# A change to a kernel

A Trainium2 kernel in Tile. Each change is traced through the code before it is run; then its result is given, and at the end why.

## The inputs

From the reference program:

~~~python
kernel_name = 'mk_conv_seq_d1_conv_nhwc128_f3ea0d'
~~~

The reference program's inputs, by name, type and shape:

~~~text
x: float32 [2, 256, 128, 128]
L0_conv_ln_t_w: float32 [128]
L0_conv_ln_t_b: float32 [128]
L0_conv_t_wi: float32 [384, 128]
L0_conv_t_bi: float32 [384]
L0_conv_t_wo: float32 [128, 128]
L0_conv_t_bo: float32 [128]
L0_conv_ln_f_w: float32 [128]
L0_conv_ln_f_b: float32 [128]
L0_conv_f_wi: float32 [384, 128]
L0_conv_f_bi: float32 [384]
L0_conv_f_wo: float32 [128, 128]
L0_conv_f_bo: float32 [128]
L0_conv_ln_n_w: float32 [128]
L0_conv_ln_n_b: float32 [128]
L0_conv_w1: float32 [512, 128]
L0_conv_b1: float32 [512]
L0_conv_w2: float32 [128, 512]
L0_conv_b2: float32 [128]
~~~

## The kernel

This version passes the check below.

~~~python
import math
from contextlib import ExitStack
from functools import partial
import concourse.bass as bass
import concourse.tile as tile
from concourse import mybir
from concourse.masks import make_identity
from concourse._compat import with_exitstack
F32 = mybir.dt.float32
BF16 = mybir.dt.bfloat16
I32 = mybir.dt.int32
AF = mybir.ActivationFunctionType
ALU = mybir.AluOpType
AX = mybir.AxisListType
PSUM = bass.MemoryType.PSUM
DRAM = bass.MemoryType.DRAM
P = 128
H = 4
D = 32
BAND = 16
EPS = 1e-5
NEG = -1e38
NT = 4
GA = 8
GB = 16
RUN = 32
SAFE = 30.0
LARGE = 1e20
EXP_SET = "natural_log_exp_and_others"
class Consts:
    pass
def load_constants(ctx, tc, x, t_wiT, t_woT, f_wiT, f_woT, w1T, w2T, cols, rows):
    nc = tc.nc
    B, T, FB, C = x.shape
    k = Consts()
    k.NI = w1T.shape[1] // P
    const = ctx.enter_context(tc.tile_pool(name="const", bufs=1))
    k.const = const
    k.cols = const.tile([P, 16], F32, name="cols_sb")
    nc.sync.dma_start(k.cols, cols)
    k.rows = const.tile([P, 3, C], F32, name="rows_sb")
    for i in range(3):
        nc.sync.dma_start(k.rows[:, i, :], rows[i : i + 1, :].partition_broadcast(P).squeeze(1))
    k.x0 = const.tile([P, NT, NT, C], F32, name="x0")
    for i in range(NT):
        f = i // (T // P) * NT
        nc.sync.dma_start(k.x0[rows_of(i)], BoundedPath.of_times(x[0], i, slice(f, f + NT)))
    def weight(src, n, name):
        t = const.tile([P, n], F32, name=name)
        nc.scalar.dma_start(t, src)
        return t
    k.wiT = (weight(t_wiT, 3 * C, "t_wiT_sb"), weight(f_wiT, 3 * C, "f_wiT_sb"))
    k.woT = (weight(t_woT, C, "t_woT_sb"), weight(f_woT, C, "f_woT_sb"))
    k.w1T = weight(w1T, k.NI * P, "w1T_sb")
    k.w2T = const.tile([P, k.NI, C], F32, name="w2T_sb")
    nc.scalar.dma_start(k.w2T, w2T.rearrange("(j p) c -> p j c", p=P))
    k.ident = const.tile([P, P], F32, name="ident")
    make_identity(nc, k.ident)
    k.mhalf = const.tile([P, NT], F32, name="mhalf")
    nc.vector.memset(k.mhalf, -0.5)
    dram = ctx.enter_context(tc.tile_pool(name="dram", bufs=1, space=DRAM))
    k.x1 = [dram.tile([T, FB, C], F32, name=f"x1_{b}") for b in range(B)]
    return k
def shifted_path(tc, k, x, out):
    nc = tc.nc
    B, T, FB, C = x.shape
    NI = k.NI
    NC_T = T // P
    scale = 1.0 / math.sqrt(D)
    with ExitStack() as ctx:
        gconst = ctx.enter_context(tc.tile_pool(name="gconst", bufs=1))
        xpool = ctx.enter_context(tc.tile_pool(name="gx", bufs=3))
        work = ctx.enter_context(tc.tile_pool(name="gwork", bufs=3))
        small = ctx.enter_context(tc.tile_pool(name="gsmall", bufs=6))
        ps_s = ctx.enter_context(tc.tile_pool(name="gps_s", bufs=2, space=PSUM))
        ps = ctx.enter_context(tc.tile_pool(name="gps", bufs=4, space=PSUM))
        ident_b = gconst.tile([P, P], BF16, name="ident_b")
        nc.vector.tensor_copy(ident_b, k.ident)
        mask_t = gconst.tile([P, 3, P], BF16, name="mask_t")
        nc.gpsimd.memset(mask_t, 0.0)
        for n in (0, 2):
            nc.gpsimd.affine_select(
                out=mask_t[:, n, :], in_=mask_t[:, n, :], compare_op=ALU.is_ge, fill=NEG, base=0,
                pattern=[[-1, P]], channel_multiplier=1,
            )
        mask_f = gconst.tile([P, NT, P], BF16, name="mask_f")
        nc.gpsimd.memset(mask_f, 0.0)
        for s in (1, -1):
            nc.gpsimd.affine_select(
                out=mask_f, in_=mask_f, compare_op=ALU.is_ge, fill=NEG, base=BAND,
                pattern=[[0, NT], [-s, P]], channel_multiplier=s,
            )
        bqs = []
        for i in (2, 7):
            t = gconst.tile([P, 1], F32, name=f"bqs{i}")
            nc.vector.tensor_scalar_mul(t, k.cols[:, i : i + 1], scale)
            bqs.append(t)
        def col(i):
            return k.cols[:, i : i + 1]
        def norm_transposed(src, w_col, b_col):
            stats = small.tile([P, NT, 6], F32, name="stats")
            mv = small.tile([P, NT, 2], F32, name="mv")
            for i in range(NT):
                nc.vector.bn_stats(stats[:, i, :], src(i))
                nc.vector.bn_aggr(mv[:, i, :], stats[:, i, :])
            rstd = small.tile([P, NT], F32, name="rstd")
            nc.gpsimd.tensor_scalar(rstd, mv[:, :, 1], EPS, None, ALU.add)
            nc.gpsimd.tensor_tensor(rstd, rstd, k.mhalf, ALU.pow)
            xh = work.tile([P, NT, C], F32, name="xh")
            xp = ps.tile([P, NT * P], F32, name="xp", tag="ps")
            for i in range(NT):
                nc.vector.tensor_scalar(
                    xh[:, i, :], src(i), mv[:, i, 0:1], rstd[:, i : i + 1], ALU.subtract, ALU.mult
                )
                nc.tensor.transpose(xp[:, i * P : (i + 1) * P], xh[:, i, :], k.ident)
            xnT = work.tile([P, NT * P], F32, name="xnT")
            nc.scalar.activation(xnT, xp, AF.Identity, bias=col(b_col), scale=col(w_col))
            return xnT
        def attention(src, dst, which, banks, mask, exp_after):
            c0 = 5 * which
            xnT = norm_transposed(src, c0, c0 + 1)
            wi, wo = k.wiT[which], k.woT[which]
            qp = ps.tile([P, NT * P], F32, name="qp", tag="ps")
            nc.tensor.matmul(qp, wi[:, 0:C], xnT, start=True, stop=True)
            qT = work.tile([P, NT * P], F32, name="qT")
            nc.scalar.activation(qT, qp, AF.Identity, bias=bqs[which], scale=scale)
            kp = ps.tile([P, NT * P], F32, name="kp", tag="ps")
            nc.tensor.matmul(kp, wi[:, C : 2 * C], xnT, start=True, stop=True)
            kT = work.tile([P, NT * P], F32, name="kT")
            nc.scalar.activation(kT, kp, AF.Identity, bias=col(c0 + 3), scale=1.0)
            vp = ps.tile([P, NT, C], F32, name="vp", tag="ps")
            for i in range(NT):
                nc.tensor.matmul(
                    vp[:, i], xnT[:, i * P : (i + 1) * P], wi[:, 2 * C : 3 * C], start=True, stop=True
                )
            v = work.tile([P, NT, C], F32, name="v")
            nc.vector.tensor_copy(v, vp)
            pT = {}
            for bi, (rows_, _) in enumerate(banks):
                nb = sum(len(ks) for _, _, ks in rows_)
                nr = len(rows_)
                for hp in range(H // 2):
                    sp = ps_s.tile([P, 2, 512], F32, name="sp")
                    for j in range(2):
                        nc.tensor.matmul(
                            sp[:, j, 0 : nb * P], ident_b, mask.rearrange("p a b -> p (a b)"),
                            start=True, stop=False,
                        )
                    for ri, (qi, n, ks) in enumerate(rows_):
                        for j in range(2):
                            r = slice((2 * hp + j) * D, (2 * hp + j + 1) * D)
                            nc.tensor.matmul(
                                sp[:, j, n * P : (n + len(ks)) * P],
                                qT[r, qi * P : (qi + 1) * P],
                                kT[r, ks[0] * P : (ks[-1] + 1) * P],
                                start=False, stop=(ri == nr - 1),
                            )
                    nmax = small.tile([P, 2, nr], F32, name="nmax")
                    if nr == nb:
                        nc.vector.tensor_reduce(
                            nmax, sp[:, :, 0 : nb * P].rearrange("p j (n k) -> p j n k", k=P),
                            AX.X, ALU.max, negate=True,
                        )
                    else:
                        for ri, (_, n, ks) in enumerate(rows_):
                            nc.vector.tensor_reduce(
                                nmax[:, :, ri : ri + 1], sp[:, :, n * P : (n + len(ks)) * P],
                                AX.X, ALU.max, negate=True,
                            )
                    p = work.tile([P, 2, nb * P], F32, name="p", tag="p")
                    rsum = small.tile([P, 2, nr], F32, name="rsum")
                    for j in range(2):
                        for ri, (_, n, ks) in enumerate(rows_):
                            e = nc.scalar.activation(
                                p[:, j, n * P : (n + len(ks)) * P],
                                sp[:, j, n * P : (n + len(ks)) * P],
                                AF.Exp, bias=nmax[:, j, ri : ri + 1], scale=1.0,
                                accum_out=rsum[:, j, ri : ri + 1],
                            )
                            order_act(e, exp_after)
                            last_exp[0] = e.ins
                    nc.vector.reciprocal(rsum, rsum)
                    if nr == nb:
                        pv = p.rearrange("p j (n k) -> p (j n) k", k=P)
                        nc.gpsimd.tensor_tensor(
                            pv, pv,
                            rsum.rearrange("p j n -> p (j n)").unsqueeze(2).to_broadcast([P, 2 * nb, P]),
                            ALU.mult,
                        )
                    else:
                        for ri, (_, n, ks) in enumerate(rows_):
                            pv = p[:, :, n * P : (n + len(ks)) * P]
                            nc.gpsimd.tensor_tensor(
                                pv, pv, rsum[:, :, ri : ri + 1].to_broadcast([P, 2, len(ks) * P]),
                                ALU.mult,
                            )
                    for j in range(2):
                        tp = ps.tile([P, 512], F32, name="tp", tag="ps")
                        for n in range(nb):
                            nc.tensor.transpose(
                                tp[:, n * P : (n + 1) * P], p[:, j, n * P : (n + 1) * P], k.ident
                            )
                        t = work.tile([P, nb * P], F32, name="pT", tag="pT", bufs=6)
                        if j == 0:
                            nc.vector.tensor_copy(t, tp[:, 0 : nb * P])
                        else:
                            nc.scalar.copy(t, tp[:, 0 : nb * P])
                        pT[bi, 2 * hp + j] = t
            op = ps.tile([P, NT * P], F32, name="op", tag="ps")
            for bi, (_, cols_) in enumerate(banks):
                for c, (ki, n, m, qi) in enumerate(cols_):
                    first = c == 0 or qi >= cols_[c - 1][3] + cols_[c - 1][2]
                    last = c == len(cols_) - 1 or cols_[c + 1][3] >= qi + m
                    for h in range(H):
                        r = slice(h * D, (h + 1) * D)
                        nc.tensor.matmul(
                            op[r, qi * P : (qi + m) * P], v[:, ki, r], pT[bi, h][:, n * P : (n + m) * P],
                            start=first, stop=last,
                        )
            oT = work.tile([P, NT * P], F32, name="oT")
            nc.scalar.activation(oT, op, AF.Identity, bias=col(c0 + 4), scale=1.0)
            yp = ps.tile([P, NT, C], F32, name="yp", tag="ps")
            for i in range(NT):
                nc.tensor.matmul(yp[:, i], oT[:, i * P : (i + 1) * P], wo, start=True, stop=True)
            nc.vector.tensor_tensor(dst, yp, dst, ALU.add)
        last_exp = [None]
        last_gelu = [None]
        def order_act(ins, after):
            if after is not None:
                tc.add_manual_dep(
                    ins.ins, after.name,
                    mybir.DependencyInfo(mybir.DependencyClass.NoSync, mybir.DependencyReason.DATA),
                    reason="activation tables",
                )
        seq_per = NT // NC_T
        banks_t = []
        for s in range(seq_per):
            a = s * NC_T
            banks_t.append(([(a, 0, [a]), (a + 1, 1, [a, a + 1])], [(a, 0, 2, a), (a + 1, 2, 1, a + 1)]))
        for b in range(B):
            xv = x[b].rearrange("(o p) f c -> p o f c", p=P)
            x1v = k.x1[b].rearrange("(o p) f c -> p o f c", p=P)
            for f0 in range(0, FB, GA):
                xt = xpool.tile([P, GA, NC_T, C], F32, name="xt", tag="x")
                for o in range(NC_T):
                    nc.sync.dma_start(xt[:, :, o, :], xv[:, o, f0 : f0 + GA, :])
                for g in range(0, GA, seq_per):
                    cur = xt[:, g : g + seq_per].rearrange("p f o c -> p (f o) c")
                    rd = work.tile([P, NT, C], F32, name="rd")
                    nc.gpsimd.tensor_tensor(
                        rd, cur, k.rows[:, 0:1, :].to_broadcast([P, NT, C]), ALU.add
                    )
                    attention(lambda i: cur[:, i, :], rd, 0, banks_t, mask_t, None)
                    for o in range(NC_T):
                        nc.sync.dma_start(
                            x1v[:, o, f0 + g : f0 + g + seq_per, :],
                            rd.rearrange("p (f o) c -> p f o c", o=NC_T)[:, :, o, :],
                        )
        banks_f = [([(i, i, [i]) for i in range(NT)], [(i, i, 1, i) for i in range(NT)])]
        for b in range(B):
            x1v = k.x1[b].rearrange("t f c -> f t c")
            outv = out[b].rearrange("t f c -> f t c")
            for t0 in range(0, T, GB):
                xt = xpool.tile([P, GB, C], F32, name="xb", tag="x")
                nc.sync.dma_start(xt, x1v[:, t0 : t0 + GB, :])
                x2 = xpool.tile([P, GB, C], F32, name="x2", tag="x2", bufs=2)
                nc.gpsimd.tensor_tensor(
                    x2, xt, k.rows[:, 1:2, :].to_broadcast([P, GB, C]), ALU.add
                )
                after = last_gelu[0]
                for g in range(0, GB, NT):
                    attention(
                        lambda i: xt[:, g + i, :], x2[:, g : g + NT, :], 1, banks_f, mask_f, after
                    )
                after = last_exp[0]
                for g in range(0, GB, NT):
                    cur = x2[:, g : g + NT, :]
                    xnT = norm_transposed(lambda i: cur[:, i, :], 10, 11)
                    hT = work.tile([P, NI, NT * P], F32, name="hT", bufs=2)
                    for j in range(NI):
                        hp_ = ps.tile([P, NT * P], F32, name="hp", tag="ps")
                        nc.tensor.matmul(hp_, k.w1T[:, j * P : (j + 1) * P], xnT, start=True, stop=True)
                        e = nc.scalar.activation(hT[:, j, :], hp_, AF.Gelu, bias=col(12 + j), scale=1.0)
                        order_act(e, after)
                        last_gelu[0] = e.ins
                    res = work.tile([P, NT, C], F32, name="res")
                    nc.gpsimd.tensor_tensor(
                        res, cur, k.rows[:, 2:3, :].to_broadcast([P, NT, C]), ALU.add
                    )
                    zp = ps.tile([P, NT, C], F32, name="zp", tag="ps")
                    for i in range(NT):
                        for j in range(NI):
                            nc.tensor.matmul(
                                zp[:, i], hT[:, j, i * P : (i + 1) * P], k.w2T[:, j, :],
                                start=(j == 0), stop=(j == NI - 1),
                            )
                    nc.vector.tensor_tensor(res, zp, res, ALU.add)
                    nc.sync.dma_start(outv[:, t0 + g : t0 + g + NT, :], res)
def fold(tc, k):
    nc = tc.nc
    const = k.const
    C = P
    scale = 1.0 / math.sqrt(D)
    tensor, vector, scalar = InOrder(tc, nc.tensor), InOrder(tc, nc.vector), InOrder(tc, nc.scalar)
    def col(i):
        return k.cols[:, i : i + 1]
    k.ones = const.tile([P, P], F32, name="ones")
    nc.vector.memset(k.ones, 1.0)
    k.wf, k.bq = [], []
    tests = const.tile([P, 6], F32, name="tests")
    with tc.tile_pool(name="foldp", bufs=2) as fp, tc.tile_pool(name="foldps", bufs=1, space=PSUM) as pp:
        scalar.preload_act_table_set(EXP_SET)
        bp = pp.tile([P, 2], F32, name="bp")
        for a in range(2):
            tensor.matmul(bp[:, a : a + 1], k.wiT[a][:, 0:C], col(5 * a + 1), start=True, stop=True)
        for a in range(2):
            c0 = 5 * a
            wf = const.tile([P, 3 * C], F32, name=f"wf{a}")
            vector.tensor_scalar(wf[:, 0:C], k.wiT[a][:, 0:C], col(c0), scale, ALU.mult, ALU.mult)
            vector.tensor_scalar(wf[:, C : 3 * C], k.wiT[a][:, C : 3 * C], col(c0), None, ALU.mult)
            bq = const.tile([P, 1], F32, name=f"bq{a}")
            vector.tensor_scalar(bq, bp[:, a : a + 1], col(c0 + 2), scale, ALU.add, ALU.mult)
            k.wf.append(wf)
            k.bq.append(bq)
        brs = []
        for a in range(2):
            brp = pp.tile([1, P], F32, name=f"brp{a}")
            tensor.matmul(brp, k.bq[a], k.ident, start=True, stop=True)
            br = fp.tile([1, P], F32, name="br")
            scalar.copy(br, brp)
            brs.append(br)
        for a in range(2):
            wf, wo = k.wf[a], k.woT[a]
            br = brs[a]
            gk = pp.tile([P, P], F32, name="gk", tag=f"gk{a}")
            tensor.matmul(gk, wf[:, C : 2 * C], wf[:, C : 2 * C], start=True, stop=True)
            gq = pp.tile([P, P], F32, name="gq", tag=f"gq{a}")
            tensor.matmul(gq, wf[:, 0:C], wf[:, 0:C], start=True, stop=False)
            tensor.matmul(gq, br, br, start=False, stop=True)
            gs = fp.tile([P, P], F32, name="gs")
            scalar.copy(gs, gk)
            vector.tensor_tensor(gs, gq, gs, ALU.mult)
            for h in range(H):
                r = rows_of(h)
                vector.tensor_reduce(tests[r, 3 * a : 3 * a + 1], gs[r, r], AX.X, ALU.add)
            for j, w in ((1, wf[:, 2 * C : 3 * C]), (2, wo)):
                sq = fp.tile([P, P], F32, name="sq")
                scalar.activation(sq, w, AF.Square, accum_out=tests[:, 3 * a + j : 3 * a + j + 1])
        tp = pp.tile([P, 6], F32, name="tp")
        tensor.matmul(tp, k.ones, tests, start=True, stop=True)
        ok = fp.tile([P, 6], F32, name="ok")
        for a in range(2):
            vector.tensor_scalar(
                ok[:, 3 * a : 3 * a + 1], tp[:, 3 * a : 3 * a + 1], SAFE * SAFE / (C * (C + 1)), None, ALU.is_le
            )
            vector.tensor_scalar(
                ok[:, 3 * a + 1 : 3 * a + 3], tp[:, 3 * a + 1 : 3 * a + 3], LARGE, None, ALU.is_le
            )
        allok = fp.tile([P, 1], F32, name="allok")
        vector.tensor_reduce(allok, ok, AX.X, ALU.min)
        flag = const.tile([P, 1], I32, name="flag")
        vector.tensor_copy(flag, allok)
    return nc.values_load(flag[0:1, 0:1], min_val=0, max_val=1)
def by_rows(t):
    return t.rearrange("p (t i q) -> p i t q", i=NT, q=D)
def by_tile(t):
    return t.rearrange("p (i t q) -> p i t q", i=NT, q=D)
class Group:
    def __init__(self, path, src, dst, before=None, store=None):
        self.path, self.src, self.dst = path, src, dst
        self.before, self.store = before, store
    def load(self):
        if self.before is not None:
            self.before()
    def bias(self):
        pass
    def statistics(self):
        path, vector = self.path, self.path.vector
        self.mv = path.small.tile([P, NT, 2], F32, name="mv", bufs=16)
        stats = path.small.tile([P, NT, 6], F32, name="stats")
        for i in range(NT):
            vector.bn_stats(stats[:, i, :], self.src()[:, i, :])
        for i in range(NT):
            vector.bn_aggr(self.mv[:, i, :], stats[:, i, :])
    def root(self):
        path, gpsimd = self.path, self.path.gpsimd
        self.rstd = path.small.tile([P, NT], F32, name="rstd", bufs=16)
        gpsimd.tensor_scalar(self.rstd, self.mv[:, :, 1], EPS, None, ALU.add)
        gpsimd.tensor_tensor(self.rstd, self.rstd, path.k.mhalf, ALU.pow)
    def root_by_scalar(self):
        path = self.path
        ln = path.small.tile([P, NT], F32, name="lnv")
        path.scalar.activation(ln, self.mv[:, :, 1], AF.Ln, bias=path.eps)
        self.root0 = path.small.tile([P, NT], F32, name="root0")
        path.scalar.activation(self.root0, ln, AF.Exp, scale=-0.5)
    def refine(self):
        path, vector, y = self.path, self.path.vector, self.root0
        t = path.small.tile([P, NT], F32, name="vy")
        vector.scalar_tensor_tensor(t, self.mv[:, :, 1], EPS, y, ALU.add, ALU.mult)
        vector.scalar_tensor_tensor(t, t, -0.5, y, ALU.mult, ALU.mult)
        self.rstd = path.small.tile([P, NT], F32, name="rstd", bufs=16)
        vector.scalar_tensor_tensor(self.rstd, t, 1.5, y, ALU.add, ALU.mult)
    def normalize(self):
        path, vector = self.path, self.path.vector
        row = D + 1
        run = 5 * row
        xh = path.work.tile([P, NT * run], F32, name="xh", bufs=2)
        self.xh = xh.rearrange("p (t c w) -> p c t w", t=NT, w=row)[:, 0:H, :, 0:D]
        for i in range(NT):
            a = i == NT - 1
            to = i * run - a * row
            vector.tensor_scalar(
                xh[:, to : to + run].rearrange("p (c w) -> p c w", w=row)[:, :, 0:D], self.src(i, a * D),
                self.mv[:, i, 0:1], self.rstd[:, i : i + 1], ALU.subtract, ALU.mult,
            )
    def turn(self):
        path = self.path
        z = path.work.tile([P, H, P], F32, name="z", bufs=2)
        path.vector.transpose(
            z.rearrange("p c (t q) -> p c t q", q=D), self.xh
        )
        self.turned = path.dram.tile([H, D, NT, P], F32, name="turned")
        for i in range(NT):
            path.sync.dma_start(self.turned[:, :, i, :].rearrange("c a x -> a c x"), z[rows_of(i)])
    def fetch(self):
        path = self.path
        self.xnT = path.work.tile([P, NT * P], F32, name="xnT")
        path.sync.dma_start(self.xnT, self.turned.rearrange("c a i x -> (c a) (i x)"))
    def first_half(self):
        pass
    def first_function(self):
        pass
    def first_mask(self):
        pass
    def second_half(self):
        pass
    def second_function(self):
        pass
    def second_mask(self):
        pass
    def queries_keys(self):
        pass
    def take_query(self):
        pass
    def take_key(self):
        pass
    def values(self):
        pass
    def take_values(self):
        pass
    def weigh(self):
        pass
    def invert(self):
        pass
    def divide(self):
        pass
    def output(self):
        pass
    def finish(self):
        pass
class Attention(Group):
    which = None
    place = {}
    def bias(self):
        self.path.gpsimd.tensor_tensor(
            self.dst(), self.src(), self.path.k.orow[self.which].unsqueeze(1).to_broadcast([P, NT, P]), ALU.add
        )
    def queries_keys(self):
        path = self.path
        wf = path.k.wf[self.which]
        self.qp = path.bank([P, NT * P], "qp", self.place.get("qp", path.held.pop("qp", None)))
        product(path, self.qp, wf[:, 0:P], self.xnT)
        self.kp = path.bank([P, NT * P], "kp", self.place.get("kp"))
        product(path, self.kp, wf[:, P : 2 * P], self.xnT)
    def take_query(self):
        path = self.path
        self.qT = path.work.tile([P, NT * P], F32, name="qT")
        path.scalar.activation(self.qT, self.qp, AF.Identity, bias=path.k.bq[self.which], scale=1.0)
    def take_key(self):
        path = self.path
        self.kT = path.work.tile([P, NT * P], F32, name="kT")
        path.scalar.copy(self.kT, self.kp)
    def values(self):
        path = self.path
        wv = path.k.wf[self.which][:, 2 * P : 3 * P]
        self.vp = path.bank([P, NT, P], "vp", self.place.get("vp"))
        for i in range(NT):
            product(path, self.vp[:, i], self.xnT[:, i * P : (i + 1) * P], wv)
    def take_values(self):
        path = self.path
        self.v = path.work.tile([P, NT, P], F32, name="v", bufs=4)
        path.scalar.copy(self.v, self.vp)
    def invert(self):
        path = self.path
        ln = path.work.tile([P, NT * P], F32, name="ln", bufs=2)
        path.scalar.activation(ln, self.rp, AF.Ln)
        self.r0 = path.work.tile([P, NT * P], F32, name="r0", bufs=2)
        path.scalar.activation(self.r0, ln, AF.Exp, scale=-1.0)
    def invert_exactly(self):
        self.r0 = None
        self.r = self.path.work.tile([P, NT * P], F32, name="ln", bufs=2)
        self.path.vector.reciprocal(self.r, self.rp)
    def divide(self):
        path, vector = self.path, self.path.vector
        if self.r0 is None:
            self.oT = path.work.tile([P, NT * P], F32, name="oT", bufs=2)
            u = path.work.tile([P, NT * P], F32, name="u", bufs=2)
            vector.tensor_tensor(by_rows(u), by_tile(self.op), by_tile(self.r), ALU.mult)
            vector.tensor_scalar(self.oT, u, -1.0, None, ALU.mult)
            return
        vector.tensor_tensor(self.rp, self.rp, self.r0, ALU.mult)
        u = path.work.tile([P, NT * P], F32, name="u", bufs=2)
        vector.scalar_tensor_tensor(u, self.rp, 2.0, self.r0, ALU.subtract, ALU.mult)
        self.oT = path.work.tile([P, NT * P], F32, name="oT", bufs=2)
        vector.tensor_tensor(by_rows(self.oT), by_tile(self.op), by_tile(u), ALU.mult)
    def output(self):
        path = self.path
        self.yp = path.bank([P, NT, P], "yp", self.place.get("yp", path.held.pop("yp", None)))
        for i in range(NT):
            product(path, self.yp[:, i], self.oT[:, i * P : (i + 1) * P], path.k.wn[self.which])
    def finish(self):
        self.path.vector.tensor_tensor(self.dst(), self.yp, self.dst(), ALU.add)
        if self.store is not None:
            self.store()
def rows_of(h):
    return slice(h * D, (h + 1) * D)
def product(path, out, weights, x, start=True, stop=True):
    for c in range(P // D):
        path.tensor.matmul(out[rows_of(c)], weights[:, rows_of(c)], x, start=start, stop=stop)
class OverTime(Attention):
    which = 0
    early, late = (1, 2), (0, 3)
    def first_tiles(self):
        path = self.path
        self.p0 = path.work.tile([P, 2, H, 2 * P], F32, name="p0", tag="p", bufs=3)
        self.s0 = {h: path.bank([P, 2, 2 * P], "sp", path.banks[f"a{h}"]) for h in range(H)}
    def second_tiles(self):
        path = self.path
        self.p1 = path.work.tile([P, 2, H, 2, P], F32, name="p1", tag="h", bufs=2)
        self.s1 = {h: path.bank([P, 2, P], "sp", path.banks[f"b{h}"]) for h in range(H)}
    def first_scores(self, h, s):
        r, a = rows_of(h), 2 * s * P
        self.path.tensor.matmul(
            self.s0[h][:, s], self.kT[r, a : a + P], self.qT[r, a : a + 2 * P], start=True, stop=True
        )
    def second_scores(self, h, s):
        r, a = rows_of(h), (2 * s + 1) * P
        self.path.tensor.matmul(
            self.s1[h][:, s], self.kT[r, a : a + P], self.qT[r, a : a + P], start=True, stop=True
        )
    def first_weights(self, heads):
        for h in heads:
            self.path.scalar.activation(self.p0[:, :, h], self.s0[h], AF.Exp)
    def second_weights(self, heads):
        for h in heads:
            self.path.scalar.activation(self.p1[:, :, h, 0], self.s1[h], AF.Exp)
    def mask(self, blk):
        path = self.path
        path.gpsimd.affine_select(
            out=blk, in_=blk, compare_op=ALU.is_ge, fill=path.zero, base=0,
            pattern=[[0, 2], [0, H], [1, P]], channel_multiplier=-1,
        )
    def mask_first(self):
        self.mask(self.p0[:, :, :, 0:P])
    def mask_second(self):
        self.mask(self.p1[:, :, :, 0])
    def add(self, s):
        self.path.gpsimd.tensor_tensor(self.p1[:, s, :, 1], self.p1[:, s, :, 0], self.p0[:, s, :, P : 2 * P], ALU.add)
    def weigh(self):
        path, v = self.path, self.v
        rp = path.bank([P, 2, 2, P], "rp", self.place.get("rp"))
        for n in range(2):
            for h in range(H):
                w = self.p1[:, :, h, 1] if n else self.p0[:, :, h, 0:P]
                path.tensor.matmul(rp[rows_of(h), :, n], path.k.ones[:, 0:D], w, start=True, stop=True)
        op = path.bank([P, 2, 2 * P], "op", self.place.get("op"))
        for s in range(2):
            for h in range(H):
                r = rows_of(h)
                path.tensor.matmul(op[r, s, :], v[:, 2 * s, r], self.p0[:, s, h], start=True, stop=False)
            for h in range(H):
                r = rows_of(h)
                path.tensor.matmul(
                    op[r, s, P : 2 * P], v[:, 2 * s + 1, r], self.p1[:, s, h, 0], start=False, stop=True
                )
        self.op = op.rearrange("p s q -> p (s q)")
        self.rp = rp.rearrange("p s n q -> p (s n q)")
def time_scores(old, new):
    if new is not None:
        new.first_tiles()
    if old is not None:
        old.second_tiles()
    for h, second, s in (
        (0, 1, 0), (1, 0, 0), (2, 0, 0), (3, 1, 0), (0, 1, 1), (3, 1, 1), (0, 0, 0), (3, 0, 0),
        (1, 0, 1), (2, 0, 1), (0, 0, 1), (3, 0, 1), (1, 1, 0), (2, 1, 0), (1, 1, 1), (2, 1, 1),
    ):
        if second and old is not None:
            old.second_scores(h, s)
        if not second and new is not None:
            new.first_scores(h, s)
class OverBands(Attention):
    which = 1
    by_vector = 1
    def scores(self, heads):
        path = self.path
        self.sp = {h: path.bank([P, NT * P], "sp") for h in heads}
        for i in range(NT):
            c = slice(i * P, (i + 1) * P)
            for h in heads:
                r = rows_of(h)
                path.tensor.matmul(self.sp[h][:, c], self.kT[r, c], self.qT[r, c], start=True, stop=True)
    def first_function(self):
        path = self.path
        for h in range(H - self.by_vector, H):
            sp = self.sp[h].rearrange("p (i q) -> p i q", i=NT)
            path.vector.tensor_tensor(sp, sp, path.band.unsqueeze(1).to_broadcast([P, NT, P]), ALU.add)
        for h in range(H):
            path.scalar.activation(self.p[:, h].rearrange("p i q -> p (i q)"), self.sp[h], AF.Exp)
    def first_mask(self):
        path = self.path
        for h in range(H - self.by_vector):
            blk = self.p[:, h]
            for s in (1, -1):
                path.gpsimd.affine_select(
                    out=blk, in_=blk, compare_op=ALU.is_ge, fill=path.zero, base=BAND,
                    pattern=[[0, NT], [-s, P]], channel_multiplier=s,
                )
    def first_half(self):
        self.p = self.path.work.tile([P, H, NT, P], F32, name="pf", tag="p", bufs=3)
        self.scores(range(H))
    def weigh(self):
        path = self.path
        path.held = dict(yp=path.turn_of_bank(), qp=path.turn_of_bank())
        self.rp = path.bank([P, NT * P], "rp")
        for h in range(H):
            path.tensor.matmul(
                self.rp[rows_of(h), :], path.k.ones[:, 0:D], self.p[:, h].rearrange("p i q -> p (i q)"),
                start=True, stop=True,
            )
        self.op = path.bank([P, NT * P], "op")
        for i in range(NT):
            c = slice(i * P, (i + 1) * P)
            for h in range(H):
                r = rows_of(h)
                path.tensor.matmul(self.op[r, c], self.v[:, i, r], self.p[:, h, i, :], start=True, stop=True)
class FeedForward(Group):
    def bias(self):
        path = self.path
        path.gpsimd.tensor_tensor(
            self.dst(), self.src(), path.k.rows[:, 2:3, :].to_broadcast([P, NT, P]), ALU.add
        )
    def hidden(self, js):
        path = self.path
        for j in js:
            self.hp[j] = path.bank([P, NT * P], "hp")
            product(path, self.hp[j], path.k.w1f[:, j * P : (j + 1) * P], self.xnT)
    def gelus(self, js):
        path = self.path
        for j in js:
            path.scalar.activation(
                by_rows(self.hT[:, j, :]), by_tile(self.hp[j]), AF.Gelu,
                bias=path.k.b1[:, j : j + 1], scale=1.0,
            )
    def first_half(self):
        self.hp = {}
        self.hT = self.path.work.tile([P, self.path.k.NI, NT * P], F32, name="hT", tag="h", bufs=2)
        self.hidden((0, 1))
    def first_function(self):
        self.gelus((0, 1))
    def second_half(self):
        self.hidden((2, 3))
    def second_function(self):
        self.gelus((2, 3))
    def weigh(self):
        path, NI = self.path, self.path.k.NI
        self.zp = path.bank([P, NT, P], "zp")
        for i in range(NT):
            for j in range(NI):
                product(
                    path, self.zp[:, i], self.hT[:, j, i * P : (i + 1) * P], path.k.w2T[:, j, :],
                    start=(j == 0), stop=(j == NI - 1),
                )
    def divide(self):
        self.path.vector.tensor_tensor(self.dst(), self.zp, self.dst(), ALU.add)
        self.store()
class InOrder:
    def __init__(self, tc, engine):
        self.tc, self.engine = tc, engine
    def __getattr__(self, name):
        emit = getattr(self.engine, name)
        def pinned(*args, **kwargs):
            return self.tc.keep_in_program_order(emit(*args, **kwargs))
        return pinned
class BoundedPath:
    def __init__(self, ctx, tc, k):
        self.tc, self.nc, self.k = tc, tc.nc, k
        self.xpool = ctx.enter_context(tc.tile_pool(name="xpool", bufs=3))
        self.work = ctx.enter_context(tc.tile_pool(name="work", bufs=3))
        self.small = ctx.enter_context(tc.tile_pool(name="small", bufs=6))
        self.ps = ctx.enter_context(tc.tile_pool(name="ps", bufs=1, space=PSUM))
        self.next_bank = 0
        self.held = {}
        self.banks = dict(zip(("a1", "a2", "b0", "b3", "a0", "a3", "b1", "b2"), range(8)))
        self.tensor, self.vector = InOrder(tc, tc.nc.tensor), InOrder(tc, tc.nc.vector)
        self.scalar, self.gpsimd = InOrder(tc, tc.nc.scalar), InOrder(tc, tc.nc.gpsimd)
        self.sync = InOrder(tc, tc.nc.sync)
        self.dram = ctx.enter_context(tc.tile_pool(name="turns", bufs=3, space=DRAM))
        self.zero = 0.0
        self.once = once = ctx.enter_context(tc.tile_pool(name="once", bufs=1))
        self.eps = once.tile([P, 1], F32, name="eps")
        tc.nc.vector.memset(self.eps, EPS)
        self.band = once.tile([P, P], F32, name="band")
        tc.nc.gpsimd.memset(self.band, 0.0)
        for s in (1, -1):
            tc.nc.gpsimd.affine_select(
                out=self.band, in_=self.band, compare_op=ALU.is_ge, fill=-1e30, base=BAND,
                pattern=[[-s, P]], channel_multiplier=s,
            )
    def turn_of_bank(self):
        i, self.next_bank = self.next_bank, (self.next_bank + 1) % 8
        return i
    def bank(self, shape, name, i=None):
        return self.ps.tile(shape, F32, name=name, tag=f"ps{self.turn_of_bank() if i is None else i}")
    @staticmethod
    def of_times(ap, i, f):
        o = ap.shape[0] // P
        return ap.rearrange("(o t q) f c -> o q t f c", o=o, q=D)[i % o][:, :, f]
    @staticmethod
    def of_bands(ap, a, n):
        return ap[a : a + n].rearrange("t (m q) c -> q (t m) c", q=D)
    def quad(self, held, name, bufs):
        held[name] = self.xpool.tile([P, NT, NT, P], F32, name=name, tag=name, bufs=bufs)
    @staticmethod
    def longer(quad, i, a):
        return quad.rearrange("p s t c -> p (s t c)")[:, i * P - a : (i + 1) * P + D - a]
    def groups(self, x, out):
        nc, k = self.nc, self.k
        B, T, FB, C = x.shape
        NC_T = T // P
        for b in range(B):
            for f0 in range(0, FB, GA):
                held = {}
                def load(g, f0=f0, b=b, held=held):
                    if b == f0 == 0:
                        held["x"] = k.x0
                        return
                    if g == 0:
                        self.quad(held, "x", 4)
                    f = f0 + g // NC_T * NT
                    self.sync.dma_start(held["x"][rows_of(g)], self.of_times(x[b], g, slice(f, f + NT)))
                def store(g, f0=f0, b=b, held=held):
                    for i in range(NT if g % 2 else 0):
                        f = f0 + i // NC_T * NT + g
                        self.sync.dma_start(
                            self.of_times(k.x1[b], i, slice(f - 1, f + 1)), held["res"][rows_of(i), :, g - 1 : g + 1]
                        )
                def part(name, g, i=None, a=0, held=held):
                    if name == "res" and name not in held:
                        self.quad(held, "res", 2)
                    if i is not None:
                        return self.longer(held[name], i * NT + g, a)
                    return held[name][:, :, g]
                for g in range(NT):
                    yield OverTime(self, partial(part, "x", g), partial(part, "res", g), partial(load, g), partial(store, g))
        for b in range(B):
            for r0 in range(0, T, RUN):
                run = []
                for t0 in range(r0, r0 + RUN, GB):
                    held = {}
                    def load(g, t0=t0, b=b, held=held):
                        if g == 0:
                            self.quad(held, "x", 4)
                            self.quad(held, "x2", 2 * RUN // GB)
                        self.sync.dma_start(
                            held["x"][rows_of(g)].rearrange("q g t c -> q (g t) c"),
                            self.of_bands(k.x1[b], t0 + NT * g, NT),
                        )
                    def store(g, t0=t0, b=b, held=held):
                        for i in range(NT if g % 2 else 0):
                            self.sync.dma_start(
                                self.of_bands(out[b], t0 + NT * i + g - 1, 2),
                                held["res"][rows_of(i), g - 1 : g + 1].rearrange("q g t c -> q (g t) c"),
                            )
                    def part(name, g, i=None, a=0, held=held):
                        if name == "res" and name not in held:
                            self.quad(held, "res", 2)
                        if i is not None:
                            return self.longer(held[name], g * NT + i, a)
                        return held[name][:, g]
                    run += [(g, part, load, store) for g in range(NT)]
                for g, part, load, _ in run:
                    yield OverBands(self, partial(part, "x", g), partial(part, "x2", g), partial(load, g))
                for g, part, _, store in run:
                    yield FeedForward(self, partial(part, "x2", g), partial(part, "res", g), None, partial(store, g))
    def fold_rest(self):
        k, tensor, vector, scalar = self.k, self.tensor, self.vector, self.scalar
        C = P
        def col(i):
            return k.cols[:, i : i + 1]
        k.wn, k.orow = [], []
        for a in range(2):
            c0 = 5 * a
            bp = self.bank([P, 1], "bp")
            tensor.matmul(bp, k.wiT[a][:, 2 * C : 3 * C], col(c0 + 1), start=True, stop=True)
            bv = self.small.tile([P, 1], F32, name="bv")
            scalar.activation(bv, bp, AF.Identity, bias=col(c0 + 4))
            wn = self.once.tile([P, C], F32, name=f"wn{a}")
            scalar.mul(wn, k.woT[a], -1.0)
            k.wn.append(wn)
            orow = self.once.tile([P, C], F32, name=f"orow{a}")
            scalar.activation(orow, k.ones, AF.Copy, scale=bv)
            op = self.bank([P, C], "op")
            tensor.matmul(op, orow, k.woT[a], start=True, stop=True)
            vector.tensor_tensor(orow, op, k.rows[:, a, :], ALU.add)
            k.orow.append(orow)
        b1p = self.bank([P, k.NI], "b1p")
        for j in range(k.NI):
            tensor.matmul(b1p[:, j : j + 1], k.w1T[:, j * P : (j + 1) * P], col(11), start=True, stop=True)
        k.b1 = self.once.tile([P, k.NI], F32, name="b1")
        vector.tensor_tensor(k.b1, b1p, k.cols[:, 12 : 12 + k.NI], ALU.add)
        k.w1f = self.once.tile([P, k.NI * P], F32, name="w1f")
        scalar.activation(k.w1f, k.w1T, AF.Copy, scale=col(10))
    def warm(self):
        for _ in range(8):
            bank = self.bank([P, 3 * P], "warm")
            self.tensor.matmul(bank, self.k.ones, self.k.wf[0], start=True, stop=True)
    def run(self, x, out):
        groups = list(self.groups(x, out))
        def do(n, *names):
            if 0 <= n < len(groups):
                for name in names:
                    getattr(groups[n], name)()
        def at(n, kind):
            return 0 <= n < len(groups) and isinstance(groups[n], kind)
        def do_at(n, kind, *names):
            if at(n, kind):
                do(n, *names)
        run0 = [i for i in range(len(groups)) if at(i, OverBands)][: RUN // NT]
        due = dict(zip(run0, (-5, -4, -4, -3, -1, 0, 1, 2)))
        due = {n: [i for i in run0 if run0[0] + due[i] == n] for n in range(-12, len(groups) + 2)}
        A = RUN // NT
        self.scalar.preload_act_table_set(EXP_SET)
        for n in range(-12, len(groups) + 2):
            feeds = [at(n - 2 + i, FeedForward) for i in range(5)]
            bands = [at(n - 2 + i, OverBands) for i in range(5)]
            turn = feeds[2] and bands[1]
            old, new = (groups[i] if at(i, OverTime) else None for i in (n, n + 1))
            if bands[2] and feeds[1]:
                self.scalar.preload_act_table_set(EXP_SET)
            do_at(n + 4, FeedForward, "root")
            do(n, "first_half", "first_function", "first_mask")
            if old is not None or new is not None:
                time_scores(old, new)
                b = self.banks
                Attention.place = dict(rp=b["b0"], op=b["b3"], yp=b["a1"], qp=b["a2"], kp=b["b1"], vp=b["b2"])
            else:
                Attention.place = {}
            if old is not None:
                old.second_weights(old.late)
            if new is not None:
                new.first_weights(new.early)
            if old is not None:
                old.second_weights(old.early)
                old.mask_second()
                old.add(0)
            if turn:
                do(n, "second_half", "second_function")
            do_at(n + 3, OverTime, "fetch")
            do_at(n + 2, (OverBands, FeedForward), "fetch")
            for i in (2 * n + 12, 2 * n + 13) if n < -2 else (n + 10,) if n < 2 else ():
                if i >= NT:
                    do(i, "load")
            if n < -8 or n >= 0:
                do(n + 12, "load")
            if n >= 0:
                do_at(n + 5, OverTime, "statistics")
                for i in due[n]:
                    do(i, "statistics")
            do_at(n + 3, (OverBands, FeedForward), "normalize", "turn")
            do_at(n + 4, OverTime, "normalize", "turn")
            if n < 0:
                do(n + 5, "statistics")
            do_at(n + 5, FeedForward, "statistics")
            if n == -4:
                self.fold_rest()
                self.warm()
            do(n - 1, "weigh")
            do(n - 1, "invert_exactly" if turn else "invert")
            if new is not None:
                new.first_weights(new.late)
                new.mask_first()
            if old is not None:
                old.add(1)
            if bands[2] or turn or old is not None:
                do(n - 2, "output", "finish")
            do(n - 1, "divide")
            if not turn:
                do(n, "second_half", "second_function")
            if n in run0:
                do(n, "bias")
            if not bands[2] and old is None:
                do_at(n, FeedForward, "bias")
                do_at(n + A, OverBands, "bias")
                if at(n - 1, FeedForward) and at(n - 2, OverBands):
                    do_at(n + A - 1, OverBands, "statistics", "root")
                if not turn:
                    do_at(n + A, OverBands, "statistics", "root")
            do_at(n + 2, OverTime, "queries_keys", "take_query", "take_key")
            do_at(n + 1, OverBands, "queries_keys", "take_query", "take_key")
            do_at(n + 5, OverTime, "root_by_scalar", "refine")
            for i in due[n]:
                do(i, "root_by_scalar", "refine")
            do_at(n, OverTime, "bias")
            if not bands[2] and not turn and old is None:
                do(n - 2, "output", "finish")
            do_at(n + 2, OverTime, "values", "take_values")
            do_at(n + 1, OverBands, "values", "take_values")
            if old is not None or new is not None:
                b = self.banks
                self.banks = dict(
                    a1=b["a1"], a2=b["a2"], b0=b["a0"], b3=b["a3"], a0=b["b0"], a3=b["b1"], b1=b["b3"], b2=b["b2"]
                )
def bounded_path(tc, k, x, out):
    with ExitStack() as ctx:
        BoundedPath(ctx, tc, k).run(x, out)
@with_exitstack
def conv_seq_kernel(
    ctx: ExitStack,
    tc: tile.TileContext,
    x: bass.AP,
    t_wiT: bass.AP,
    t_woT: bass.AP,
    f_wiT: bass.AP,
    f_woT: bass.AP,
    w1T: bass.AP,
    w2T: bass.AP,
    cols: bass.AP,
    rows: bass.AP,
    out: bass.AP,
):
    k = load_constants(ctx, tc, x, t_wiT, t_woT, f_wiT, f_woT, w1T, w2T, cols, rows)
    bounded = fold(tc, k)
    with tc.If(bounded > 0) as cmp:
        bounded_path(tc, k, x, out)
    with cmp.Else():
        shifted_path(tc, k, x, out)
def kernel(**inputs):
    import numpy as np
    import concourse.bacc as bacc
    from concourse.bass_utils import run_bass_kernel_spmd
    a = {k.removeprefix("L0_conv_"): np.asarray(v) for k, v in inputs.items()}
    C = a["x"].shape[-1]
    columns = []
    for k in ("t", "f"):
        columns += [a[f"ln_{k}_w"], a[f"ln_{k}_b"], *a[f"{k}_bi"].reshape(3, C)]
    columns += [a["ln_n_w"], a["ln_n_b"], *a["b1"].reshape(-1, C)]
    arrays = {
        "x": a["x"],
        "t_wiT": a["t_wi"].T,
        "t_woT": a["t_wo"].T,
        "f_wiT": a["f_wi"].T,
        "f_woT": a["f_wo"].T,
        "w1T": a["w1"].T,
        "w2T": a["w2"].T,
        "cols": np.stack(columns, axis=1),
        "rows": np.stack([a["t_bo"], a["f_bo"], a["b2"]]),
    }
    arrays = {f"in_{k}": np.ascontiguousarray(v) for k, v in arrays.items()}
    nc = bacc.Bacc("TRN2", target_bir_lowering=False, num_devices=1)
    args = [
        nc.dram_tensor(k, v.shape, mybir.dt.from_np(v.dtype), kind="ExternalInput").ap()
        for k, v in arrays.items()
    ]
    args.append(nc.dram_tensor("out", a["x"].shape, F32, kind="ExternalOutput").ap())
    with tile.TileContext(nc, schedule_with_timeline_sim=True) as tc:
        conv_seq_kernel(tc, *args)
    r = run_bass_kernel_spmd(nc, [arrays], core_ids=[0])
    return r.results[0]["out"]
~~~

## The check

Each version is built for the chip and then run in the instruction-level simulator with its race detector on. The run must end, and the outputs must be finite and agree with the reference within bounds. A version can fail by a data race, a semaphore race, a deadlock, NaN or inf, wrong values, a read of memory that it has not written, or a refusal by the build. The simulator fills memory that was never written with NaN and refuses most reads of bytes that still belong to an earlier tile. Tile gives a tile its slot at its first write; tiles of one tag take their slots in the order in which the code first writes them, while other ready work may be reordered; a deadlock over slots is found when the kernel is built. The race detector takes semaphore waits and drains, with what follows from them, as order. Queue order serves between TensorE's matmuls and transposes, except in the row-tile case below; on another engine it does not order a compute instruction's write after an earlier compute instruction's read, whatever the distance. It also counts as data races, when nothing orders them, two engines on one PSUM bank and 32-partition quadrant, reads included; two matmuls from different row tiles of one tiling mode into one bank and quadrant; and two Pool instructions in which different Q7 cores both read or both write the same 16 partitions, the cores being counted from each operand's start partition. A wait on an engine's compute instruction covers its earlier compute instructions. Most reads of SBUF or PSUM bytes last written under another tensor's name are refused, padding included.

## Change 1, to the kernel above

~~~diff
--- before.py
+++ after.py
@@ -25,6 +25,9 @@
 GB = 16
 RUN = 32
 SAFE = 30.0
+BANK = 512
+LIMIT = 60.0
+HALF = P // 2
 LARGE = 1e20
 EXP_SET = "natural_log_exp_and_others"
 class Consts:
@@ -605,15 +608,23 @@
         path = self.path
         self.sp = {h: path.bank([P, NT * P], "sp") for h in heads}
         for i in range(NT):
-            c = slice(i * P, (i + 1) * P)
-            for h in heads:
-                r = rows_of(h)
-                path.tensor.matmul(self.sp[h][:, c], self.kT[r, c], self.qT[r, c], start=True, stop=True)
+            for e in range(2):
+                keys = slice(e * HALF, (e + 1) * HALF)
+                a = i * P + e * (HALF - BAND)
+                q = slice(a, a + HALF + BAND)
+                for h in heads:
+                    r = rows_of(h)
+                    path.tensor.matmul(
+                        self.sp[h][keys, q], self.kT[r, i * P + e * HALF : i * P + (e + 1) * HALF], self.qT[r, q],
+                        start=True, stop=True,
+                    )
     def first_function(self):
         path = self.path
         for h in range(H - self.by_vector, H):
             sp = self.sp[h].rearrange("p (i q) -> p i q", i=NT)
-            path.vector.tensor_tensor(sp, sp, path.band.unsqueeze(1).to_broadcast([P, NT, P]), ALU.add)
+            path.vector.scalar_tensor_tensor(
+                sp, sp, LIMIT, path.band.unsqueeze(1).to_broadcast([P, NT, P]), ALU.min, ALU.add
+            )
         for h in range(H):
             path.scalar.activation(self.p[:, h].rearrange("p i q -> p (i q)"), self.sp[h], AF.Exp)
     def first_mask(self):
@@ -697,7 +708,8 @@
         self.xpool = ctx.enter_context(tc.tile_pool(name="xpool", bufs=3))
         self.work = ctx.enter_context(tc.tile_pool(name="work", bufs=3))
         self.small = ctx.enter_context(tc.tile_pool(name="small", bufs=6))
-        self.ps = ctx.enter_context(tc.tile_pool(name="ps", bufs=1, space=PSUM))
+        ps = ctx.enter_context(tc.tile_pool(name="ps", bufs=1, space=PSUM))
+        self.ps = [ps.tile([P, BANK], F32, name=f"bank{i}", tag=f"bank{i}") for i in range(8)]
         self.next_bank = 0
         self.held = {}
         self.banks = dict(zip(("a1", "a2", "b0", "b3", "a0", "a3", "b1", "b2"), range(8)))
@@ -720,7 +732,12 @@
         i, self.next_bank = self.next_bank, (self.next_bank + 1) % 8
         return i
     def bank(self, shape, name, i=None):
-        return self.ps.tile(shape, F32, name=name, tag=f"ps{self.turn_of_bank() if i is None else i}")
+        flat = self.ps[self.turn_of_bank() if i is None else i][:, 0 : math.prod(shape[1:])]
+        if len(shape) == 2:
+            return flat
+        names = "abc"[: len(shape) - 1]
+        sizes = dict(zip(names, shape[1:]))
+        return flat.rearrange(f"p ({' '.join(names)}) -> p {' '.join(names)}", **sizes)
     @staticmethod
     def of_times(ap, i, f):
         o = ap.shape[0] // P
~~~

### Trace

1. Hunks.
- Hunk 1 adds `BANK = 512`, `LIMIT = 60.0`, `HALF = 64`.
- Hunk 2a, `OverBands.scores`: each 128×128 score block becomes two matmuls, 64 keys × 80 queries, into PSUM `sp[h]`.
- Hunk 2b, `first_function`: the add of `band` on head 3 becomes `scalar_tensor_tensor` with `min(sp, 60) + band`, in place in PSUM.
- Hunk 3: `self.ps` becomes eight tiles `[128, 512]` fp32, `bank0`..`bank7`, alive for the whole bounded path.
- Hunk 4: `bank()` returns a view of one of those tiles instead of a new tile under tag `ps{i}`.

2. Score indices. `a = i*128 + e*48`, width 80. For i=0: e=0 writes partitions 0:64, columns 0:80; e=1 writes partitions 64:128, columns 48:128. For i=2: columns 256:336 and 304:384. For i=3: 384:464 and 432:512, inside the bank. Keys are `kT[r, i*128+e*64 : +64]`. The stationary operand is 32×64, the moving one 32×80, and the output starts at partition 0 or 64, both legal tile positions.

3. Is the band covered? The mask keeps |p−q| ≤ 16. Keys 0..63 need q ≤ 79, written. Keys 64..127 need q ≥ 48, written. Unwritten corners: partitions 0:64 × local columns 80:128 (distance ≥ 17) and partitions 64:128 × 0:48 (distance ≥ 17). Both lie wholly out of band, provided position along the axis equals the band index. `of_bands` is `"t (m q) c -> q (t m) c"` and the layout into `xnT` is untouched, with the same mask constants, so key and query positions mean what they meant before.

4. Accumulation flags. Every score matmul has `start=True, stop=True`, so each overwrites; cleared bits leave data in place. The four heads are different row tiles, and `self.sp` takes four successive `turn_of_bank()` values, hence four different banks. Within one bank all writes come from the row tile `rows_of(h)`.

5. Who wrote the corners? `activation(self.p[:, h]..., self.sp[h], AF.Exp)` and the head-3 instruction read the whole bank, corners included. The bytes belong to tile `bank{i}`, one name for the whole path. `warm()` at n=−4 writes all eight banks, 128 partitions, columns 0:384 (`[P, 3 * P]`, eight turns). Columns 384:512 come from the OverTime phase, which precedes the first OverBands group: `qp`, `kp`, `vp`, `yp`, `rp`, `op` and `s0` are all full 128×512 writes. In the dict, `a1`=0 and `a2`=1 stay fixed and take `s0[1]`, `s0[2]`; `b2`=7 takes `vp`. Banks 2..6 rotate: new a0=b0, a3=b1, b0=a0, b3=a3, b1=b3. Bank 4 starts as a0, 5 as a3, 2 as b0 then a0, 6 as b1 then a3, 3 as b3, b1, then a3. Each is fully written within a few trips. No unwritten or foreign-name read arises.

6. What do the corners hold? Stale finite data from the bank's previous users, such as `qp`, `kp`, `vp`, `op`, `yp`, `hp`, `zp`, `rp`. Head 3: `min(stale, 60) + (−1e30)` gives about −1e30, Exp gives 0; in band the scores are bounded by `SAFE = 30`, so the min changes nothing. Operands: one PSUM tensor input, one SBUF broadcast, an immediate, fp32 output to PSUM; legal. A bank later reused as `sp` of another head can hold −1e30 in corners, which also gives 0.

7. Heads 0..2 go to Exp unclamped; `affine_select` with fill 0 comes afterwards. Can a corner hold a value above about 88.7? `rp` holds softmax row sums, `ones[:, 0:D]` against p. In bands a sum has at most 33 terms, in time up to 256. `divide` runs `tensor_tensor(self.rp, self.rp, self.r0, ALU.mult)` in place, turning the whole bank into about 1, before the bank is handed on. The exception is `invert_exactly` on `turn` trips, where `rp` stays raw (33 terms), and the point of reading relative to `divide`.

8. Bank order in steady bands, per trip n: sp ×4 (turns 0–3), held yp, qp (4, 5), rp (6), op (7), then yp and qp from held, kp (next turn 8), vp (9). Ten turns per trip, so the start advances by 2. With start s: sp on s..s+3, yp s+4, qp s+5, rp s+6, op s+7, kp s, vp s+1. Next trip sp covers s+2..s+5: two old sp banks, yp, qp. These hold scores, masked values and projections of moderate size. `rp` at s+6 becomes the next held yp and is overwritten fully. Is a live value clobbered? qp (s+5) is read by `take_query` in trip n, before trip n+1's scores in program order; yp is read by `finish` in trip n. Old sp corners are never overwritten by scores, but are not transformed for heads 0..2.

9. Transition from time to bands. At n = first bands group, `old` is None; `do(n - 1, "weigh")` comes after `first_half`. The last OverTime `rp` of group n−2 was written and divided in trip n−1, so it reads about 1. Its `op` is raw: unnormalised sums of p·v over up to 256 keys. With p near 1 and mixed-sign v these grow roughly as the square root, tens at most for unit-scale v. Input values are not printed, so overflow past 88 is possible but not shown. After the FeedForward groups, sp lands on `hp` or `zp` leftovers, of moderate size.

10. Ordering with permanent tiles. With single-slot tags a new tile waited for the release of the old one; now Tile tracks read-after-write and write-after-read on the same tile, with same-bank serialisation between engines. Is a bank reused while its earlier view is still wanted? Before, that would have been a slot deadlock at build, since tag `ps{i}` had one slot and program order is pinned by `InOrder`; the turn sequence is unchanged, so each view's last read still precedes the next first write.

11. Row tiles. The Trainium skill, PSUM — Partial Sum Buffer, says different row tiles may not access one bank together. Successive users of one bank can be different row tiles, for example sp of head 2 on s+2, then head 0 next trip. Between them stands the Exp read: it waits on the old matmuls, and the new matmuls wait on it as write-after-read, at bank granularity across engines. Every user has such a reader except `warm`, whose successors are `qp`/`kp`/`vp` full-row products and s0 and s1 scores in another tiling mode. `fold_rest` banks are read before reuse. The e=1 matmul (quadrants 2, 3) overlaps bytes that the earlier Exp read, so it has its own edge.

12. Shapes and space. `bank([P, 1])` gives `[:, 0:1]`; `[P, 2, 2, P]` gives names a, b, c with 512 elements; `[P, 2, P]` 256. PSUM use is 8 × 2 KiB as before, after `foldps` closes.

13. Weighing. No certain fault. The riskiest access is the unclamped Exp over stale corners for heads 0..2; the bytes are written under the bank's own name, the large `rp` sums are scaled by `tensor_tensor(self.rp, self.rp, self.r0, ALU.mult)`, and `affine_select` zeroes the corners. Residual risks, in order: an inf on the way, then a row-tile race. The forecast is a pass.

Verdict before the run: it passes the check (chance of passing: 66 in 100).

### Result

The version passed the check.

## Why change 1 passed

A near version read memory that it had not written, or went out of bounds:

~~~text
RuntimeError: Attempt to read data for psum tensor sp_21031 (id: 1813) accessed memory that's potentially conflicting with
  - yp_20960 (line 733, id: 1809)
~~~

From that version to this one:

~~~diff
--- before.py
+++ after.py
@@ -26,4 +26,5 @@
 RUN = 32
 SAFE = 30.0
+BANK = 512
 LIMIT = 60.0
 HALF = P // 2
@@ -708,5 +709,6 @@
         self.work = ctx.enter_context(tc.tile_pool(name="work", bufs=3))
         self.small = ctx.enter_context(tc.tile_pool(name="small", bufs=6))
-        self.ps = ctx.enter_context(tc.tile_pool(name="ps", bufs=1, space=PSUM))
+        ps = ctx.enter_context(tc.tile_pool(name="ps", bufs=1, space=PSUM))
+        self.ps = [ps.tile([P, BANK], F32, name=f"bank{i}", tag=f"bank{i}") for i in range(8)]
         self.next_bank = 0
         self.held = {}
@@ -731,5 +733,10 @@
         return i
     def bank(self, shape, name, i=None):
-        return self.ps.tile(shape, F32, name=name, tag=f"ps{self.turn_of_bank() if i is None else i}")
+        flat = self.ps[self.turn_of_bank() if i is None else i][:, 0 : math.prod(shape[1:])]
+        if len(shape) == 2:
+            return flat
+        names = "abc"[: len(shape) - 1]
+        sizes = dict(zip(names, shape[1:]))
+        return flat.rearrange(f"p ({' '.join(names)}) -> p {' '.join(names)}", **sizes)
     @staticmethod
     def of_times(ap, i, f):
~~~

The split scores leave two corners of every 128×128 block unwritten: partitions 0:64 × local columns 80:128, and partitions 64:128 × columns 0:48. `first_function` still reads each bank whole, in the head-3 `scalar_tensor_tensor` and in `activation(..., self.sp[h], AF.Exp)`.

The deciding rule comes from the check: most reads of bytes last written under another tensor's name are refused. In the near version `bank()` made a fresh tile per call, so the corners of a new `sp` still belonged to the slot's previous tenant. The message shows this: `sp_21031` read against `yp_20960`. It does not name the reader; likely one of those two reads. The same `bank()` line stood in the original passing kernel, where each score matmul wrote all 128 partitions and the full column block `c`, so `sp` owned all 512 columns before any read.

The line `self.ps = [ps.tile([P, BANK], ...) for i in range(8)]`, with `bank()` returning views, gives each bank one name, so the corners are that tile's own earlier data. The corners lie at distance 17 or more, beyond `BAND = 16`: `affine_select` zeroes them for heads 0..2, and `min(sp, LIMIT) + band`, about −1e30 there, makes their Exp 0 for head 3. The Exp of heads 0..2 still takes stale values unclamped; other inputs and the chip: not run.

The trace in hindsight. The forecast was right. Step 5 decided it: one name per bank, every byte written before the first bands group.

Step 10 is false in "that would have been a slot deadlock at build": a first write traced before the old tile's later read would simply wait for that read, and deadlocks only if that read depends, by pinned order or otherwise, on that write. Its conclusion stands.

Step 7 calls `invert_exactly` "the exception"; the `ones` sums also span corners of `p`, but those are zeroed first, so 33 terms holds.

Step 9 stops at group n−2, but the last OverTime group is n−1: it is weighed and divided in trip n, after `first_half`, and trip n+1 puts `sp` on the banks of its `rp` (about 1 by then) and its raw `op`.

Steps 8 and 9 guessed magnitudes of stale data from unprinted inputs. The pass settles, for these inputs, that no inf reached an output and that no row-tile race (step 11) was reported.

To carry over. When matmuls are narrowed to write only part of a PSUM tile that a later instruction still reads whole, list the unwritten bytes, check under which tile name they were last written, and check that the stale values are clamped or masked before they are summed.
